# A change to a kernel

A Trainium2 kernel in raw Bass. Each change is traced through the code before it is run; then its result is given, and at the end why.

## The inputs

From the reference program:

~~~python
kernel_name = 'mk_audio_tower_d1_tok_audfeat256_r4_8ae835'
~~~

The reference program's inputs, by name, type and shape:

~~~text
x: float32 [64, 64, 256]
L0_tok_w: float32 [1, 64]
L0_tok_b: float32 [1]
L0_attn_wq: float32 [1024, 64]
L0_attn_wkv: float32 [128, 64]
L0_attn_wo: float32 [64, 1024]
L0_attn_q_norm_w: float32 [64]
L0_attn_k_norm_w: float32 [64]
L0_ffn_router_w: float32 [8, 64]
L0_ffn_w1: float32 [8, 64, 64]
L0_ffn_b1: float32 [8, 64]
L0_ffn_w2: float32 [8, 64, 64]
L0_ffn_b2: float32 [8, 64]
~~~

## The kernel

This version passes the check below. Parts that the changes do not touch are left out, as marked.

~~~python
from contextlib import ExitStack
import numpy as np
import concourse.bass as bass
from concourse import mybir
F32 = mybir.dt.float32
F32R = mybir.dt.float32r
I32 = mybir.dt.int32
ALU = mybir.AluOpType
ACT = mybir.ActivationFunctionType
AX = mybir.AxisListType.X
B, F, TIME, K = 64, 64, 256, 8
W = TIME // K
D = F
H = 16
E = 8
P = 128
NPAIR = H // 2
HALVES = 2
RB = B // HALVES
NT = RB * W // P
TOK = NT * P
NJ = B // 2 // HALVES
EPS_LN = 1e-5
EPS_RMS = 1.1920929e-07
NEG = -1e30
RSQRT_MAGIC = 0x5F3759DF
SEG = [(0, NT), (NT, NT // 2), (NT + NT // 2, NT // 2)]
GPSIMD_SUMS = [(2,), (1, 2, 3)]
SQ_RING = 4
PROB_RING = 4
WARM_UP = 22
C_ID, C_COS, C_SIN, C_MASK, C_ROW, C_SELC, C_ONES, C_IDX, C_END = np.cumsum(
    [0, P, D, D, W, 32, (E // 2) * P, NPAIR * 32, E]).tolist()
def shape_constants():
    c = np.zeros((P, C_END), np.float32)
    p = np.arange(P)
    c[:, C_ID:C_COS] = np.eye(P)
    freqs = np.float32(10000.0) ** (np.float32(-2.0) * np.arange(D // 2, dtype=np.float32) / np.float32(D))
    theta = np.arange(W, dtype=np.float32)[:, None] * freqs[None, :].astype(np.float32)
    cos, sin = np.cos(theta).astype(np.float32), np.sin(theta).astype(np.float32)
    c[:, C_COS:C_SIN] = np.repeat(cos, 2, axis=1)[p % W]
    c[:, C_SIN:C_MASK] = (np.repeat(sin, 2, axis=1) * np.tile([-1.0, 1.0], D // 2))[p % W]
    c[:, C_MASK:C_ROW] = np.where(np.arange(W)[None, :] <= (p % W)[:, None], 0.0, NEG)
    q = np.arange(32)
    c[:, C_ROW:C_SELC] = (p[:, None] % 64) == (32 * (q // 16) + q % 16)[None, :]
    for pr in range(E // 2):
        for e2 in range(2):
            rows = [r for r in range(2 * E) if r % E == 2 * pr + e2]
            c[rows, C_SELC + pr * P + 64 * e2:C_SELC + pr * P + 64 * e2 + 64] = 1.0
    for pair in range(NPAIR):
        for h2 in range(2):
            c[64 * h2:64 * h2 + 64, C_ONES + pair * 32 + 2 * pair + h2] = 1.0
    c[:, C_IDX:C_END] = (E - np.arange(E))[None, :]
    rot = np.zeros((P, W, P), np.float32)
    for h2 in range(2):
        for i in range(D // 2):
            a, b = 64 * h2 + 2 * i, 64 * h2 + 2 * i + 1
            rot[a, :, a], rot[b, :, b] = cos[:, i], cos[:, i]
            rot[b, :, a], rot[a, :, b] = -sin[:, i], sin[:, i]
    return c, rot.reshape(P, W * P)
def pe_order():
    jobs = []
    def add(region, *key):
        jobs.append((key, region))
    turn = [0]
    def add01(*key):
        add("P%d" % (turn[0] % 2), *key)
        turn[0] += 1
    def squares(hf, pairs):
        for p in pairs:
            add("", "squares", hf, p)
    def attention(hf, extra, between={}):
        for T in range(NT + 4):
            if T < NT:
                add01("S", hf, T)
            if 3 <= T < NT + 3:
                add("B4", "PT", hf, T - 3)
            for f in between.get(T, []):
                f()
# ... lines 80 to 85 left out
    def one(region, *key):
        return lambda: add(region, *key)
# ... lines 88 to 181 left out
def audio_tower(nc, x, tok_w_t, tok_b, wq_t, wkv_t, wo_t, q_norm_w, k_norm_w, router_t, w1_t, b1_t, w2, b2,
                const, rot, out):
    jobs = pe_order()
    region_of, use_of, uses = {}, {}, {}
# ... lines 186 to 188 left out
    with ExitStack() as ctx:
        def sb(name, shape, dt=F32):
            return ctx.enter_context(nc.sbuf_tensor(name, shape, dt))
        def sem(name):
            return ctx.enter_context(nc.semaphore(name))
        ps = {r: ctx.enter_context(nc.psum_tensor("ps_" + r, [P, 1024], F32)) for r in ("P0", "P1", "P2")}
        ps |= {r: ctx.enter_context(nc.psum_tensor("ps_" + r, [P, 512], F32)) for r in ("B4", "B5")}
        filled = {r: sem("filled_" + r) for r in ps}
        freed = {r: sem("freed_" + r) for r in ps}
        qr_sb = sb("qr_sb", [P, RB, NPAIR, W])
        raw = qr_sb[:, :, :, :].rearrange("p b a t -> p (b a t)")
        wq_raw, wkv_raw, w1_raw, router_raw = (raw[:, a:b] for a, b in ((0, 1024), (1024, 1152), (1152, 1664), (1664, 1672)))
        cst = sb("cst", [P, C_END])
        ident = cst[:, C_ID:C_COS]
        rot_sb = sb("rot_sb", [P, W, P])
        w2_sb = sb("w2_sb", [P, E // 2, D])
# ... lines 205 to 215 left out
        w1s = sb("w1s", [P, 2, E * D], F32R)
        woT = sb("woT", [P, NPAIR, D])
        row_sel = sb("row_sel", [P, 32, D], F32R)
        expert_sel = sb("expert_sel", [P, E // 2, P], F32R)
        x_sb = sb("x_sb", [P, HALVES * NJ, TIME])
# ... lines 221 to 227 left out
        KEYS = (RB + 1) * 2 * W
# ... lines 229 to 232 left out
        after_prod = prod[:, :, :].rearrange("p r n -> p (r n)")
        probT = after_prod[:, 0:1024].rearrange("p (r q g n) -> p r q g n", r=2, q=2, g=2)
        h2_sb = after_prod[:, 1024:2048].rearrange("p (n f) -> p n f", f=D)
        gateT = row_sel[:, :, :].rearrange("p a f -> p (a f)")
        h_sb = sb("h_sb", [P, HALVES * NT, D])
        ktmp = sb("ktmp", [P, 2, NT, D])
        key_tmp = sb("key_tmp", [P, NT, D])
        ln_sb = sb("ln_sb", [P, NT, 2, D])
        stat = sb("stat", [P, 8, NT])
        xs = sb("xs", [P, TOK], F32R)
        kv_sb = sb("kv_sb", [P, NT, P])
        kn = sb("kn", [P, NT, 2, D])
        q_sb = sb("q_sb", [P, NPAIR, TOK])
        o_sb = q_sb
        sq_sb = sb("sq_sb", [P, SQ_RING, TOK])
        ssq_sb = sb("ssq_sb", [P, 256])
        prob = sq_sb[:, 0:2, :].rearrange("p q n -> p (q n)").rearrange("p (r g j h s) -> p r g j h s", r=PROB_RING, g=2, j=4, h=2)
        rq = sb("rq", [P, HALVES, NT, 2, 4, 2])
        row_stat = sb("row_stat", [P, PROB_RING, 3, 16])
        ln2_sb = ln_sb
        xs2 = xs
        rt = sb("rt", [P, 8, NT, E])
        r1 = sb("r1", [P, 6, NT])
        gate = sb("gate", [P, HALVES * NT, 2 * E], F32R)
        hid = rot_sb[:, :, :].rearrange("p t m -> p (t m)").rearrange("p (r n) -> p r n", r=E // 2)
        z_sb = after_x[:, 7104:7616]
        s_cst, s_rot, s_tokw, s_tokb, s_wq, s_wsm, s_w1, s_wff, s_wo, s_out = (
            sem(n) for n in ("cst_in", "rot_in", "tokw_in", "tokb_in", "wq_in", "wsmall_in", "w1_in", "wffn_in", "wo_in", "out_stored"))
        s_x = [[sem(f"x_in{h}{g}") for g in range(2)] for h in range(HALVES)]
        names = ("wz_zero zeros_ready zeroed weights_hi weights_ready row_selectors expert_selectors dve_link score_shift pool_exp pool_w_ready pooled pooled_p "
                 "ln_ready xs_hi kn_ready values_in q_squared q_squared_p squares_used keys_rotated pool_link scales scales_moved masked logits_ready prob_exp "
                 "prob_sums prob_ready ln2_ready xs2_hi gate_exp gate_ready").split()
        S = {n: sem(n) for n in names}
        block = ctx.enter_context(nc.Block())
        def wait_filled(eng, *key):
            r = region_of[key]
            eng.wait_ge(filled[r], use_of[key])
            return ps[r]
        def is_freed(*key):
            return freed[region_of[key]]
        def wait_freed(eng, *key):
            eng.wait_ge(freed[region_of[key]], use_of[key])
        def gate_cols(s):
            return P * SEG[s][0]
        def hidden(s):
            t0, nt = SEG[s]
            if s == 1:
                return sq_sb[:, 2:4, :].rearrange("p q n -> p (q n)").rearrange("p (r n) -> p r n", r=E // 2)
            return hid[:, :, P * (t0 % NT):P * (t0 % NT + nt)]
        def move_scales(copy, hf):
            yv = rq_stat[:, 1, :].rearrange("p (n g a h) -> p n g a h", n=NT, g=2, a=4)
            for j4 in range(4):
                for a in range(4):
                    last = copy(rq[32 * a:32 * a + 32, hf, :, :, j4, :], yv[32 * j4:32 * j4 + 32, :, :, a, :])
            return last
        def rotated(k):
            return qr_sb[:, :, :, 4 * k:4 * k + 4].rearrange("p b a t -> p t a b")
        def square_slot_free(eng, hf, p):
            if p >= SQ_RING:
                eng.wait_ge(S["squares_used"], (NPAIR - 1) * hf + p - SQ_RING + 1)
            elif hf:
                wait_filled(eng, "PT", 0, NT - 1)
        @block.sync
        def _(sp):
            xv = x.rearrange("(j c) f t -> (c f) j t", c=2)
            for hf in range(HALVES):
                if hf:
                    sp.wait_ge(s_x[0][0], 16)
                for g in range(2):
                    j = NJ * hf + 8 * g
                    sp.dma_start(x_sb[:, j:j + 8, :], xv[:, j:j + 8, :]).then_inc(s_x[hf][g], 16)
                    if j == 0:
                        sp.wait_ge(S["wz_zero"], 1)
                        sp.dma_start(wz[64:128, 31:32], tok_w_t).then_inc(s_tokw, 16)
            sp.dma_start(w1_raw[0:64, :], w1_t).then_inc(s_w1, 16)
            sp.dma_start(w1_raw[64:128, :], w1_t).then_inc(s_w1, 16)
            sp.dma_start(rot_sb[:, :, :], rot.rearrange("p (t m) -> p t m", t=W)).then_inc(s_rot, 16)
            sp.dma_start(w2_sb[:, :, :], w2.rearrange("(a e) f m -> (e f) a m", e=2)).then_inc(s_wff, 16)
            sp.dma_start(b1_sb[:, :], b1_t).then_inc(s_wff, 16)
            sp.dma_start(woT[:, :, :], wo_t.rearrange("p (a m) -> p a m", a=NPAIR)).then_inc(s_wo, 16)
            sp.wait_ge(S["zeroed"], 1)
            sp.dma_start(b2_sb[0:E, :], b2).then_inc(s_wff, 16)
            sp.dma_start(b2_sb[E:2 * E, :], b2).then_inc(s_wff, 16)
            for s, (t0, nt) in enumerate(SEG):
                wait_freed(sp, "zT", s)
                sp.dma_start(out[:, t0:t0 + nt, :], h2_sb[:, t0:t0 + nt, :]).then_inc(s_out, 16)
            sp.wait_ge(s_out, 16 * len(SEG))
        @block.gpsimd
        def _(pool):
            def rows(n):
                return prob[:, n % PROB_RING, :, :, :, :].rearrange("p g j h s -> p (g j h) s")
            def scale(hf, T):
                n = NT * hf + T
                pool.wait_ge(S["masked"], n + 1)
                link(nc.gpsimd.tensor_tensor(rows(n), rows(n), row_stat[:, n % PROB_RING, 0, :].unsqueeze(2).to_broadcast([P, 16, W]),
                                             ALU.subtract))
                pool.wait_ge(S["scales_moved"], hf + 1)
                r = rq[:, hf, T, :, :, :].rearrange("p g j h -> p (g j h)")
                nc.gpsimd.tensor_tensor(rows(n), rows(n), r.unsqueeze(2).to_broadcast([P, 16, W]),
                                        ALU.mult).then_inc(S["logits_ready"], 1)
            def normalise(hf, T):
                n = NT * hf + T
                pool.wait_ge(S["prob_sums"], n + 1)
                nc.gpsimd.tensor_tensor(rows(n), rows(n), row_stat[:, n % PROB_RING, 2, :].unsqueeze(2).to_broadcast([P, 16, W]),
                                        ALU.mult).then_inc(S["prob_ready"], 1)
            nc.gpsimd.memset(wz[:, :], 0.0).then_inc(S["wz_zero"], 1)
            nc.gpsimd.memset(zeros[:, :], 0.0).then_inc(S["zeros_ready"], 1)
            nc.gpsimd.memset(b2_sb[:, :], 0.0).then_inc(S["zeroed"], 1)
            def squares(hf, p):
                wait_freed(pool, "A", hf, 0, p // 2)
                square_slot_free(pool, hf, p)
                nc.gpsimd.tensor_tensor(sq_sb[:, p % SQ_RING, 0:512], q_sb[:, p, 0:512], q_sb[:, p, 0:512],
                                        ALU.mult).then_inc(S["q_squared_p"], 1)
            steps = [0]
            def link(ins):
                steps[0] += 1
                ins.then_inc(S["pool_link"], 1)
                pool.wait_ge(S["pool_link"], steps[0])
            def rope(hf):
# ... lines 352 to 354 left out
                k, b = kv_sb[:, :, 0:D], key_tmp[:, :, :]
                cos, sin = (cst[:, o:o + D].unsqueeze(1).to_broadcast([P, NT, D]) for o in (C_COS, C_SIN))
                kp, bp, sp_ = (a.rearrange("p n (i c) -> p n i c", c=2) for a in (k, b, sin))
                for c in range(2):
# ... lines 359 to 362 left out
            def lo_part(parts, raw_w):
                nc.gpsimd.tensor_tensor(parts[:, 1, :], raw_w, parts[:, 0, :].bitcast(F32), ALU.subtract)\
                    .then_inc(S["weights_ready"], 1)
            def window_sum(hf, i):
                n = 4 * hf + i
                wait_freed(pool, "wb", hf, i)
                v = prod[:, n % 2, :].rearrange("p (w k) -> p w k", k=K)
                add_ = nc.gpsimd.tensor_tensor
                link(add_(v[:, :, 0:4], v[:, :, 0:4], v[:, :, 4:8], ALU.add))
                link(add_(v[:, :, 0:2], v[:, :, 0:2], v[:, :, 2:4], ALU.add))
                if hf:
                    wait_filled(pool, "hT", 1)
                add_(pooledT[:, 4 * W * i:4 * W * (i + 1)].unsqueeze(2), v[:, :, 0:1], v[:, :, 1:2], ALU.add)\
                    .then_inc(S["pooled_p"], 1)
            pool.wait_ge(S["weights_hi"], 1)
# ... lines 378 to 381 left out
            lo_part(routerT, router_raw)
            pool.wait_ge(s_w1, 32)
            link(nc.gpsimd.tensor_copy(w1s[:, 0, :], w1_raw))
            lo_part(w1s, w1_raw)
            pool.wait_ge(s_cst, 16)
            for p in range(4):
                squares(0, p)
            wait_freed(pool, "wb", 0, 3)
            nc.gpsimd.memset(key_block[:, :, :], 0.0).then_inc(S["zeroed"], 1)
            rope(0)
            for p in range(4, NPAIR):
                squares(0, p)
            for i in range(1, 4):
                window_sum(1, i)
            nc.gpsimd.memset(value_block[:, :, :], 0.0).then_inc(S["zeroed"], 1)
            for hf in range(HALVES):
                if hf:
                    for p in range(NPAIR):
                        squares(hf, p)
                for T in range(NT + 1):
                    if T < NT:
                        scale(hf, T)
                    if T >= 1:
                        normalise(hf, T - 1)
                if hf == 0:
                    rope(1)
                    wait_filled(pool, "wb", 1, 3)
                    nc.gpsimd.memset(gateT[:, :].bitcast(F32), 0.0).then_inc(S["zeroed"], 1)
        @block.scalar
        def _(act):
            act.wait_ge(S["wz_zero"], 1)
            act.dma_start(wz[0:64, 30:31], tok_w_t).then_inc(s_tokw, 16)
            act.dma_start(tokb_sb[:, :], tok_b.rearrange("(a o) -> a o", a=1).to_broadcast([P, 1])).then_inc(s_tokb, 16)
            act.dma_start(cst[:, :], const).then_inc(s_cst, 16)
            act.wait_ge(S["zeros_ready"], 1)
            nc.scalar.activation(first_exp[:, :], zeros[:, 0:1], ACT.Exp)
            for c in range(2):
                r = slice(D * c, D * c + D)
                act.dma_start(wq_raw[r, :], wq_t).then_inc(s_wq, 16)
                act.dma_start(wkv_raw[r, :], wkv_t).then_inc(s_wsm, 16)
                act.dma_start(router_raw[r, :], router_t).then_inc(s_wsm, 16)
            act.dma_start(norm_w[:, 0, :], q_norm_w.rearrange("(a d) -> a d", a=1).to_broadcast([P, D])).then_inc(s_wsm, 16)
            act.dma_start(norm_w[:, 1, :], k_norm_w.rearrange("(a d) -> a d", a=1).to_broadcast([P, D])).then_inc(s_wsm, 16)
            def copy(o, i):
                return nc.scalar.activation(o, i, ACT.Copy)
            def pool_exp(hf):
                r = slice(64 * hf, 64 * hf + 64)
                act.wait_ge(S["score_shift"], hf + 1)
                nc.scalar.activation(pool_w[r, :], score_sb[r, :], ACT.Exp).then_inc(S["pool_exp"], 1)
            def h_out(q):
                t = wait_filled(act, "hT", q)
                copy(h_sb[:, 4 * q:4 * q + 4, :], t[:, 0:256].rearrange("p (n f) -> p n f", f=D)).then_inc(is_freed("hT", q), 1)
            def xs_hi(q):
                t = wait_filled(act, "xT", q)
                if q >= 2:
                    wait_filled(act, "A", 0, 1, 3)
                    wait_filled(act, "kv", 1)
                copy(xs[:, 512 * (q % 2):512 * (q % 2) + 512], t[:, :]).then_inc(S["xs_hi"], 1)
            def kv_out(q):
                t = wait_filled(act, "kv", q)
                if q == 2:
                    act.wait_ge(S["values_in"], 4)
                copy(kv_sb[:, 4 * (q % 2):4 * (q % 2) + 4, :], t[:, 0:512].rearrange("p (n f) -> p n f", f=P))\
                    .then_inc(is_freed("kv", q), 1)
            def keys_in(hf):
                t = wait_filled(act, "KT", hf)
                act.wait_ge(S["zeroed"], 2)
                if hf:
                    wait_filled(act, "S", 0, NT - 1)
                for h2 in range(2):
                    r = slice(64 * h2, 64 * h2 + 64)
                    i = copy(key_block[r, 0:RB, W * h2:W * h2 + W], t[r, :].rearrange("p (b s) -> p b s", s=W))
                i.then_inc(is_freed("KT", hf), 1)
            def q_out(hf, c, q):
                t = wait_filled(act, "A", hf, c, q)
                if hf and q == 0:
                    wait_filled(act, "OP", c)
                copy(q_sb[:, 2 * q:2 * q + 2, 512 * c:512 * c + 512], t[:, :].rearrange("p (a n) -> p a n", a=2))\
                    .then_inc(is_freed("A", hf, c, q), 1)
            def q_square(hf, p):
                wait_freed(act, "A", hf, 1, p // 2)
                square_slot_free(act, hf, p)
                nc.scalar.activation(sq_sb[:, p % SQ_RING, 512:1024], q_sb[:, p, 512:1024],
                                     ACT.Square).then_inc(S["q_squared"], 1)
            def qr_out(hf, k):
                t = wait_filled(act, "D", hf, k)
                if k == 0 and hf:
                    wait_filled(act, "S", 0, NT - 1)
                elif k == 0:
                    act.wait_ge(S["weights_ready"], 4)
                copy(rotated(k), t[:, :].rearrange("p (t a b) -> p t a b", t=4, a=NPAIR)).then_inc(is_freed("D", hf, k), 1)
            def values_in(hf, j4):
                wait_freed(act, "kv", 2 * hf)
# ... lines 475 to 480 left out
                for h2 in range(2):
                    q = 2 * (j4 % 2) + h2
                    i = copy(vb[32 * q:32 * q + 32, :, j4, D * h2:D * h2 + D], kv_sb[32 * j4:32 * j4 + 32, :, D:2 * D])
                i.then_inc(S["values_in"], 1)
            def exp_out(hf, T):
                n = NT * hf + T
                act.wait_ge(S["logits_ready"], n + 1)
                e = prob[:, n % PROB_RING, :, :, :, :].rearrange("p g j h s -> p (g j h s)")
                nc.scalar.activation(e, e, ACT.Exp).then_inc(S["prob_exp"], 1)
            def attended_out(hf, T):
                t = wait_filled(act, "PV", hf, T)
                if T == 0:
                    wait_filled(act, "D", hf, 7)
                copy(o_sb[:, :, P * T:P * T + P].rearrange("p a (j t) -> p j a t", j=4),
                     t[:, :].rearrange("p (j a t) -> p j a t", j=4, a=NPAIR)).then_inc(is_freed("PV", hf, T), 1)
            def probT_out(hf, T):
                t = wait_filled(act, "PT", hf, T)
                copy(probT[:, T % 2, :, :, :], t[:, :].rearrange("p (g r n) -> p r g n", g=2, r=2))\
                    .then_inc(is_freed("PT", hf, T), 1)
            def attn(hf, extra):
                for T in range(NT + 4):
                    if 3 <= T < NT + 3:
                        probT_out(hf, T - 3)
                    if T >= 4:
                        attended_out(hf, T - 4)
                    if T < NT:
                        exp_out(hf, T)
                    for f in extra.get(T, []):
                        f()
            def y_out(q):
                t = wait_filled(act, "OP", q)
                o = 256 * (q % 2)
                copy(y_sb[:, o:o + 256], t[:, 0:256]).then_inc(is_freed("OP", q), 1)
            def xs2_hi(s):
                t0, nt = SEG[s]
                t = wait_filled(act, "x2T", s)
                if s == 0:
                    wait_filled(act, "A", 1, 1, 3)
                    wait_filled(act, "kv", 3)
                elif s == 1:
                    wait_filled(act, "L1", 0, 3)
                    wait_filled(act, "lg", 0)
                copy(xs2[:, P * (t0 % NT):P * (t0 % NT + nt)], t[:, 0:P * nt]).then_inc(S["xs2_hi"], 1)
            def gate_exp(s):
                nt = SEG[s][1]
                wait_freed(act, "lg", s)
                nc.scalar.activation(rt[:, 0, 0:nt, :], rt[:, 0, 0:nt, :], ACT.Exp).then_inc(S["gate_exp"], 1)
            def gateT_out(s):
                t0, nt = SEG[s]
                t = wait_filled(act, "cT", s)
                act.wait_ge(S["zeroed"], 4)
                copy(gateT[0:2 * E, gate_cols(s):gate_cols(s) + P * nt], t[0:2 * E, 0:P * nt]).then_inc(is_freed("cT", s), 1)
            def gelu(s):
                t0, nt = SEG[s]
                if s == 0:
                    act.wait_ge(s_wff, 64)
                if s != 1:
                    wait_filled(act, *(("L2", 0) if s else ("D", 1, 7)))
                for i in range(nt // 2):
                    t = wait_filled(act, "L1", s, i)
                    n = 8 // nt
                    for a in range(n):
                        pr = n * i + a
                        ins = nc.scalar.activation(hidden(s)[:, pr, :],
                                                   t[:, P * nt * a:P * nt * (a + 1)], ACT.Gelu, bias=b1_sb[:, pr:pr + 1])
                    ins.then_inc(is_freed("L1", s, i), 1)
            def z_out(s):
                n = 64 * SEG[s][1]
                o = 256 * (s == 2)
                t = wait_filled(act, "L2", s)
                if s:
                    wait_filled(act, "zT", 0)
                copy(z_sb[:, o:o + n], t[:, 0:n]).then_inc(is_freed("L2", s), 1)
            def rotated_out(hf):
                for p in range(4):
                    q_square(hf, p)
                qr_out(hf, 0)
                if hf:
                    keys_in(hf)
                    qr_out(hf, 1)
                for p in range(4, NPAIR):
                    q_square(hf, p)
                if hf == 0:
                    qr_out(hf, 1)
                qr_out(hf, 2)
            act.wait_ge(s_cst, 16)
            copy(row_sel[:, :, :], cst[:, C_ROW:C_SELC].unsqueeze(2).to_broadcast([P, 32, D])).then_inc(S["row_selectors"], 1)
            pool_exp(0)
            act.wait_ge(s_wq, 32)
            copy(wqT[:, 0, :], wq_raw).then_inc(S["weights_hi"], 1)
            h_out(0)
            xs_hi(0)
            act.wait_ge(s_wsm, 16 * 6)
            copy(wkvT[:, 0, :], wkv_raw).then_inc(S["weights_hi"], 1)
            copy(routerT[:, 0, :], router_raw).then_inc(S["weights_hi"], 1)
            q_out(0, 0, 0)
            h_out(1)
            for q in range(1, 4):
                q_out(0, 0, q)
            xs_hi(1)
            kv_out(0)
            q_out(0, 1, 0)
            kv_out(1)
            pool_exp(1)
            for q in range(1, 4):
                q_out(0, 1, q)
            rotated_out(0)
            for k in range(3, 6):
                qr_out(0, k)
            h_out(2)
            keys_in(0)
            qr_out(0, 6)
            h_out(3)
            qr_out(0, 7)
            act.wait_ge(S["scales"], 1)
            move_scales(copy, 0).then_inc(S["scales_moved"], 1)
            for j4 in range(4):
                values_in(0, j4)
# ... lines 599 to 623 left out
            z_out(0)
            gelu(2)
            gateT_out(2)
            z_out(1)
            z_out(2)
        @block.vector
        def _(dve):
            chain = [0]
            def link(ins):
                chain[0] += 1
                ins.then_inc(S["dve_link"], 1)
                dve.wait_ge(S["dve_link"], chain[0])
            tt, ts, red, stt = (nc.vector.tensor_tensor, nc.vector.tensor_scalar, nc.vector.tensor_reduce,
                                nc.vector.scalar_tensor_tensor)
            def bc(a, n):
                return a.unsqueeze(len(a.shape)).to_broadcast([*a.shape, n])
            def rsqrt(y, v, t):
                link(ts(t.bitcast(I32), v.bitcast(I32), 1, None, ALU.logical_shift_right))
                link(ts(y.bitcast(I32), t.bitcast(I32), -1.0, float(RSQRT_MAGIC), ALU.mult, ALU.add))
                for step in range(3):
                    link(tt(t, y, y, ALU.mult))
                    link(stt(out=t, in0=t, scalar=-0.5, in1=v, op0=ALU.mult, op1=ALU.mult))
                    last = stt(out=y, in0=t, scalar=1.5, in1=y, op0=ALU.add, op1=ALU.mult)
                    if step < 2:
                        link(last)
                return last
            def expert_selectors():
                dve.wait_ge(s_cst, 16)
                nc.vector.tensor_copy(expert_sel[:, :, :], cst[:, C_SELC:C_ONES].rearrange("p (a n) -> p a n", n=P))\
                    .then_inc(S["expert_selectors"], 1)
            def key_gains():
                dve.wait_ge(s_wsm, 16 * 6)
                link(stt(out=key_gain[:, :], in0=norm_w[:, 0, :], scalar=float(D) ** -0.5, in1=norm_w[:, 1, :],
                         op0=ALU.mult, op1=ALU.mult))
            def pool_softmax(hf):
                r = slice(64 * hf, 64 * hf + 64)
                t = wait_filled(dve, "score", hf)
                sc, pw = score_sb[r, :], pool_w[r, :]
                mx, sm, inv = (win_stat[r, i, :] for i in range(3))
                dve.wait_ge(s_tokb, 16)
                ts(sc, t[r, 0:TIME], tokb_sb[r, :], None, ALU.add).then_inc(is_freed("score", hf), 1)
                wait_freed(dve, "score", hf)
                v = sc.rearrange("p (w k) -> p w k", k=K)
                link(red(mx, v, AX, ALU.max))
                tt(v, v, bc(mx, K), ALU.subtract).then_inc(S["score_shift"], 1)
                dve.wait_ge(S["pool_exp"], hf + 1)
                v = pw.rearrange("p (w k) -> p w k", k=K)
                link(red(sm, v, AX, ALU.add))
                link(nc.vector.reciprocal(inv, sm))
                link(tt(v, v, bc(inv, K), ALU.mult))
                other = slice(64 - 64 * hf, 128 - 64 * hf)
                link(nc.vector.tensor_copy(pool_ws[r, hf, :], pw))
                tt(pool_ws[other, hf, :], pw, pool_ws[r, hf, :].bitcast(F32), ALU.subtract)\
                    .then_inc(S["pool_w_ready"], 1)
# ... lines 678 to 694 left out
            def layernorm(o, h, nt):
                sm, ss, v, y, t = (stat[:, i, 0:nt] for i in range(5))
                dev, sqd = ktmp[:, 0, 0:nt, :], ktmp[:, 1, 0:nt, :]
                link(red(sm, h, AX, ALU.add))
                link(stt(out=dev, in0=bc(sm, D), scalar=-1.0 / D, in1=h, op0=ALU.mult, op1=ALU.add))
                link(tt(sqd, dev, dev, ALU.mult))
                link(red(ss, sqd, AX, ALU.add))
                link(ts(v, ss, 1.0 / D, EPS_LN, ALU.mult, ALU.add))
                link(rsqrt(y, v, t))
                d2 = dev.unsqueeze(2).to_broadcast([P, nt, 2, D])
                y2 = y.unsqueeze(2).unsqueeze(3).to_broadcast([P, nt, 2, D])
                return tt(o, d2, y2, ALU.mult)
            def ln1(q, nq):
                for i in range(q, q + nq):
                    wait_freed(dve, "hT", i)
                if q == 2:
                    wait_filled(dve, "xT", 1)
                c = 4 * (q % 2)
                layernorm(ln_sb[:, c:c + 4 * nq, :, :], h_sb[:, 4 * q:4 * (q + nq), :], 4 * nq).then_inc(S["ln_ready"], nq)
            def xs_lo(q):
                t = wait_filled(dve, "xT", q)
                dve.wait_ge(S["xs_hi"], q + 1)
                o = xs[64:128, 512 * (q % 2):512 * (q % 2) + 512]
                tt(o, t[64:128, :], o.bitcast(F32), ALU.subtract).then_inc(is_freed("xT", q), 1)
            def keys(hf):
# ... lines 720 to 722 left out
                link(ts(v, ss, 1.0 / D, EPS_RMS, ALU.mult, ALU.add))
                link(rsqrt(y, v, t))
                a = ktmp[:, 0, :, :]
                link(tt(a, kv_sb[:, :, 0:D], bc(y, D), ALU.mult))
                if hf:
                    wait_filled(dve, "KT", 0)
                g = key_gain[:, :].unsqueeze(1).unsqueeze(1).to_broadcast([P, NT, 2, D])
                tt(kn[:, :, :, :], a.unsqueeze(2).to_broadcast([P, NT, 2, D]), g, ALU.mult)\
                    .then_inc(S["kn_ready"], 1)
            def ssq_out(hf):
                t = wait_filled(dve, "ss", hf)
                nc.vector.tensor_copy(ssq_sb[:, :], t[:, 0:256]).then_inc(is_freed("ss", hf), 1)
            def query_scales(hf):
                t = wait_filled(dve, "ssT", hf)
                v, y, tmp = (rq_stat[:, i, :] for i in range(3))
                tv = t[:, 0:256].rearrange("p (i c h) -> p c i h", i=2, c=4)[:, :, :, 0:H]
                ts(v.rearrange("p (c i h) -> p c i h", c=4, i=2), tv, 1.0 / D, EPS_RMS, ALU.mult, ALU.add)\
                    .then_inc(is_freed("ssT", hf), 1)
                wait_freed(dve, "ssT", hf)
                rsqrt(y, v, tmp).then_inc(S["scales"], 1)
                dve.wait_ge(S["scales"], hf + 1)
                if hf:
                    move_scales(nc.vector.tensor_copy, hf).then_inc(S["scales_moved"], 1)
            def mask(hf, T):
                n = NT * hf + T
                t = wait_filled(dve, "S", hf, T)
                if n >= PROB_RING:
                    m = n - PROB_RING
                    wait_filled(dve, "PT", m // NT, m % NT)
                e16 = prob[:, n % PROB_RING, :, :, :, :].rearrange("p g j h s -> p (g j) h s")
                sv = t[:, :].rearrange("p (n x) -> p n x", x=P)[:, :, 0:2 * W].rearrange("p n (h s) -> p n h s", h=2)
                m = cst[:, C_MASK:C_ROW].unsqueeze(1).unsqueeze(1).to_broadcast([P, 8, 2, W])
                tt(e16, sv, m, ALU.add).then_inc(is_freed("S", hf, T), 1)
                wait_freed(dve, "S", hf, T)
                e = prob[:, n % PROB_RING, :, :, :, :].rearrange("p g j h s -> p (g j h) s")
                red(row_stat[:, n % PROB_RING, 0, :], e, AX, ALU.max).then_inc(S["masked"], 1)
            def sums(hf, T):
                n = NT * hf + T
                dve.wait_ge(S["prob_exp"], n + 1)
                e = prob[:, n % PROB_RING, :, :, :, :].rearrange("p g j h s -> p (g j h) s")
                link(red(row_stat[:, n % PROB_RING, 1, :], e, AX, ALU.add))
                nc.vector.reciprocal(row_stat[:, n % PROB_RING, 2, :], row_stat[:, n % PROB_RING, 1, :])\
                    .then_inc(S["prob_sums"], 1)
            def attn(hf, extra):
                for T in range(NT + 1):
                    if T < NT:
                        mask(hf, T)
                    if T >= 1:
                        sums(hf, T - 1)
                    for f in extra.get(T, []):
                        f()
            def ln2(s):
                t0, nt = SEG[s]
                for q in range(t0 // 4, (t0 + nt) // 4):
                    t = wait_filled(dve, "yT", q)
                    tv = t[:, 0:256].rearrange("p (i c m) -> p c i m", c=2, m=D)
                    h, h2 = (b[:, 4 * q:4 * q + 4, :].rearrange("p (c i) m -> p c i m", c=2) for b in (h_sb, h2_sb))
                    tt(h2, tv, h, ALU.add).then_inc(is_freed("yT", q), 1)
                    wait_freed(dve, "yT", q)
                h2 = h2_sb[:, t0:t0 + nt, :]
                wait_filled(dve, *(("x2T", 0) if s else ("xT", 3)))
                o = ln2_sb[:, t0 % NT:t0 % NT + nt, :, :]
                layernorm(o, h2, nt).then_inc(S["ln2_ready"], 1)
                dve.wait_ge(S["ln2_ready"], s + 1)
                link(tt(h2, h2, o[:, :, 0, :], ALU.add))
            def xs2_lo(s):
                t0, nt = SEG[s]
                t = wait_filled(dve, "x2T", s)
                dve.wait_ge(S["xs2_hi"], s + 1)
                o = xs2[64:128, P * (t0 % NT):P * (t0 % NT + nt)]
                tt(o, t[64:128, 0:P * nt], o.bitcast(F32), ALU.subtract).then_inc(is_freed("x2T", s), 1)
            def router(s):
                nt = SEG[s][1]
                t = wait_filled(dve, "lg", s)
                lg = t[:, 0:nt * E].rearrange("p (n e) -> p n e", e=E)
                m0 = r1[:, 0, 0:nt]
                link(red(m0, lg, AX, ALU.max))
                tt(rt[:, 0, 0:nt, :], lg, bc(m0, E), ALU.subtract).then_inc(is_freed("lg", s), 1)
            def top2(s):
                t0, nt = SEG[s]
                p_, e1, o1, p2, e2, o2, cc = (rt[:, i, 0:nt, :] for i in range(7))
                sm, m1, m2, x1, dn = (r1[:, i, 0:nt] for i in range(1, 6))
                idx = cst[:, C_IDX:C_END].unsqueeze(1).to_broadcast([P, nt, E])
                dve.wait_ge(S["gate_exp"], s + 1)
                red(sm, p_, AX, ALU.add)
                def largest(q, m, eq, o):
                    link(red(m, q, AX, ALU.max))
                    link(tt(eq, q, bc(m, E), ALU.is_equal))
                    link(tt(eq, eq, idx, ALU.mult))
                    link(red(x1, eq, AX, ALU.max))
                    link(tt(o, eq, bc(x1, E), ALU.is_equal))
                largest(p_, m1, e1, o1)
                link(stt(out=p2, in0=o1, scalar=-4.0, in1=p_, op0=ALU.mult, op1=ALU.add))
                largest(p2, m2, e2, o2)
                link(tt(cc, o1, o2, ALU.add))
                link(tt(cc, cc, p_, ALU.mult))
                link(tt(m1, m1, m2, ALU.add))
                link(stt(out=sm, in0=sm, scalar=1e-12, in1=m1, op0=ALU.mult, op1=ALU.max))
                link(nc.vector.reciprocal(dn, sm))
                link(tt(cc, cc, bc(dn, E), ALU.mult))
                g = gate[:, t0:t0 + nt, :]
                link(nc.vector.tensor_copy(g[:, :, 0:E], cc))
                tt(g[:, :, E:2 * E], cc, g[:, :, 0:E].bitcast(F32), ALU.subtract).then_inc(S["gate_ready"], 1)
            def gate_hidden(s, i):
                t0, nt = SEG[s]
                n = 8 // nt
                wait_freed(dve, "L1", s, i)
                t = wait_filled(dve, "cb", s, i)
                h = hidden(s)[:, n * i:n * (i + 1), :]
                tt(h, t[:, :].rearrange("p (a n) -> p a n", a=n), h, ALU.mult).then_inc(is_freed("cb", s, i), 1)
            def finish(s):
                t0, nt = SEG[s]
                t = wait_filled(dve, "zT", s)
                tv = t[:, 0:64 * nt].rearrange("p (i c m) -> p c i m", c=2, m=D)
                r = h2_sb[:, t0:t0 + nt, :].rearrange("p (c i) m -> p c i m", c=2)
                tt(r, tv, r, ALU.add).then_inc(is_freed("zT", s), 1)
# ... lines 839 to 885 left out
        def _(pe):
            mm, turn = nc.tensor.matmul, nc.tensor.transpose
            def claim(*key):
                r = region_of[key]
                if use_of[key] > 1:
                    pe.wait_ge(freed[r], use_of[key] - 1)
                return ps[r]
            def done(ins, *key):
                ins.then_inc(filled[region_of[key]], 1)
            def warm_up():
                pe.wait_ge(S["zeros_ready"], 1)
                for _ in range(WARM_UP):
                    mm(ps["B4"][0:64, 0:64], zeros[:, :], zeros[:, :], start=True, stop=True)
            def score(hf):
                pe.wait_ge(s_tokw, 32)
                o = claim("score", hf)
                for g in range(2):
                    pe.wait_ge(s_x[hf][g], 16)
                    for jj in range(8):
                        i = mm(o[64 * hf + 32 * g:64 * hf + 32 * g + 32, 0:TIME], wz[:, 30 - 2 * jj:62 - 2 * jj],
                               x_sb[:, NJ * hf + 8 * g + jj, :], start=jj == 0, stop=jj == 7)
                done(i, "score", hf)
            def wb(hf, q):
                pe.wait_ge(S["row_selectors"], 1)
                pe.wait_ge(S["pool_w_ready"], hf + 1)
                o = claim("wb", hf, q)
                for j in range(4):
                    jj = 4 * q + j
                    i = mm(o[:, TIME * j:TIME * (j + 1)], row_sel[:, 2 * jj:2 * jj + 2, :].rearrange("p a f -> p (a f)"),
                           pool_ws[:, hf, :], start=True, stop=True)
                done(i, "wb", hf, q)
            def hT(q):
                by_pool = sum(m % 4 in GPSIMD_SUMS[m // 4] for m in range(2 * q + 2))
                pe.wait_ge(S["pooled"], 2 * q + 2 - by_pool)
                if by_pool:
                    pe.wait_ge(S["pooled_p"], by_pool)
                o = claim("hT", q)
                for j in range(2):
                    c = P * (2 * (q % 2) + j)
                    i = turn(o[:, P * j:P * j + P], pooledT[:, c:c + P], ident)
                done(i, "hT", q)
            def xT(q):
                pe.wait_ge(S["ln_ready"], q + 1)
                o = claim("xT", q)
                for T in range(4):
                    i = turn(o[:, P * T:P * T + P], ln_sb[:, 4 * (q % 2) + T, :, :].rearrange("p c d -> p (c d)"), ident)
                done(i, "xT", q)
            def kv(q):
                wait_freed(pe, "xT", q)
                pe.wait_ge(S["weights_ready"], 2)
                o = claim("kv", q)
                for T in range(4):
                    x_ = xs[:, 512 * (q % 2) + P * T:512 * (q % 2) + P * T + P]
                    for part in range(2):
                        i = mm(o[:, P * T:P * T + P], x_, wkvT[:, part, :], start=part == 0, stop=part == 1)
                done(i, "kv", q)
            def A(hf, c, q):
                pe.wait_ge(S["weights_ready"], 1)
                wait_freed(pe, "xT", 2 * hf + c)
                o = claim("A", hf, c, q)
                for a in range(2):
                    p = 2 * q + a
                    for part in range(2):
                        i = mm(o[:, 512 * a:512 * a + 512], wqT[:, part, P * p:P * p + P], xs[:, 512 * c:512 * c + 512],
                               start=part == 0, stop=part == 1)
                done(i, "A", hf, c, q)
            def KT(hf):
                pe.wait_ge(S["kn_ready"], hf + 1)
                o = claim("KT", hf)
                for T in range(NT):
                    i = turn(o[:, P * T:P * T + P], kn[:, T, :, :].rearrange("p c d -> p (c d)"), ident)
                done(i, "KT", hf)
            def square_sums(hf, p):
                pe.wait_ge(S["q_squared_p"], NPAIR * hf + p + 1)
                pe.wait_ge(S["q_squared"], NPAIR * hf + p + 1)
                o = claim("ss", hf) if p == 0 else ps[region_of["ss", hf]]
                for c in range(4):
                    i = mm(o[32 * c:32 * c + 32, 0:256], cst[:, C_ONES + 32 * p:C_ONES + 32 * p + 32],
                           sq_sb[:, p % SQ_RING, 256 * c:256 * c + 256], start=p == 0, stop=p == NPAIR - 1)
                if p < NPAIR - 1:
                    i.then_inc(S["squares_used"], 1)
                else:
                    done(i, "ss", hf)
            def ssT(hf):
                wait_freed(pe, "ss", hf)
                o = claim("ssT", hf)
                for j in range(2):
                    i = turn(o[:, P * j:P * j + P], ssq_sb[:, P * j:P * j + P], ident)
                done(i, "ssT", hf)
            def Dj(hf, k):
                pe.wait_ge(s_rot, 16)
                if k == 0:
                    wait_freed(pe, "A", hf, 1, 2)
                    wait_freed(pe, "A", hf, 1, 3)
                o = claim("D", hf, k)
                qv = q_sb[:, :, :].rearrange("p a (b t) -> p a b t", t=W)
                for t in range(4):
                    i = mm(o[:, 256 * t:256 * t + 256], rot_sb[:, 4 * k + t, :], qv[:, :, :, 4 * k + t],
                           start=True, stop=True)
                done(i, "D", hf, k)
# ... lines 986 to 998 left out
            def PT(hf, T):
                n = NT * hf + T
                pe.wait_ge(S["prob_ready"], n + 1)
                o = claim("PT", hf, T)
                for g in range(2):
                    for r in range(2):
                        c = P * (2 * g + r)
                        i = turn(o[:, c:c + P], prob[:, n % PROB_RING, g, 2 * r:2 * r + 2, :, :].rearrange("p j h s -> p (j h s)"),
                                 ident)
                done(i, "PT", hf, T)
            def PV(hf, T):
                n = NT * hf + T
                wait_freed(pe, "PT", hf, T)
                pe.wait_ge(S["values_in"], 4 * (hf + 1))
                o = claim("PV", hf, T)
                for j4 in range(4):
                    i = mm(o[:, 256 * j4:256 * j4 + 256], value_block[:, 4 * T + j4, :],
                           probT[:, n % 2, j4 // 2, :, :].rearrange("p g n -> p (g n)"), start=True, stop=True)
                done(i, "PV", hf, T)
            def OP(q):
                wait_freed(pe, "PV", q // 2, 4 * (q % 2) + 3)
                pe.wait_ge(s_wo, 16)
                o = claim("OP", q)
                for a in range(NPAIR):
                    for c in range(2):
                        x0 = 512 * (q % 2) + 256 * c
                        i = mm(o[64 * c:64 * c + 64, 0:256], woT[:, a, :], o_sb[:, a, x0:x0 + 256],
                               start=a == 0, stop=a == NPAIR - 1)
                done(i, "OP", q)
            def turned(src, x0, n, src_key, *key):
                wait_freed(pe, *src_key)
                o = claim(*key)
                for j in range(n):
                    i = turn(o[:, P * j:P * j + P], src[:, x0 + P * j:x0 + P * j + P], ident)
                done(i, *key)
            def x2T(s):
                t0, nt = SEG[s]
                pe.wait_ge(S["ln2_ready"], s + 1)
                o = claim("x2T", s)
                for T in range(nt):
                    i = turn(o[:, P * T:P * T + P], ln2_sb[:, t0 % NT + T, :, :].rearrange("p c d -> p (c d)"), ident)
                done(i, "x2T", s)
            def lg(s):
                t0, nt = SEG[s]
                wait_freed(pe, "x2T", s)
                o = claim("lg", s)
                for T in range(nt):
                    c = P * (t0 % NT + T)
                    for part in range(2):
                        i = mm(o[:, E * T:E * T + E], xs2[:, c:c + P], routerT[:, part, :],
                               start=part == 0, stop=part == 1)
                done(i, "lg", s)
            def cT(s):
                t0, nt = SEG[s]
                pe.wait_ge(S["gate_ready"], s + 1)
                o = claim("cT", s)
                for T in range(nt):
                    i = turn(o[0:2 * E, P * T:P * T + P], gate[:, t0 + T, :].bitcast(F32), ident)
                done(i, "cT", s)
            def L1(s, i):
                t0, nt = SEG[s]
                wait_freed(pe, "x2T", s)
                pe.wait_ge(S["weights_ready"], 4)
                o = claim("L1", s, i)
                for c in range(2):
                    pr, x0 = (i, 512 * c) if nt == 8 else (2 * i + c, P * (t0 % NT))
                    for part in range(2):
                        ins = mm(o[:, 512 * c:512 * c + 512], w1s[:, part, P * pr:P * pr + P],
                                 xs2[:, x0:x0 + 512], start=part == 0, stop=part == 1)
                done(ins, "L1", s, i)
            def cb(s, i):
                t0, nt = SEG[s]
                pe.wait_ge(S["expert_selectors"], 1)
                wait_freed(pe, "cT", s)
                o = claim("cb", s, i)
                for c in range(2):
                    pr, x0 = (i, 512 * c) if nt == 8 else (2 * i + c, gate_cols(s))
                    ins = mm(o[:, 512 * c:512 * c + 512], expert_sel[:, pr, :], gateT[:, x0:x0 + 512], start=True, stop=True)
                done(ins, "cb", s, i)
            def L2(s):
                pe.wait_ge(s_wff, 64)
                o = claim("L2", s)
                n = 64 * SEG[s][1]
                g0 = gate_cols(s)
                for c in range(2):
                    mm(o[64 * c:64 * c + 64, 0:n], b2_sb[:, :], gateT[:, g0 + n * c:g0 + n * (c + 1)].bitcast(F32),
                       start=True, stop=False)
                second_layer(o, s, 0)
                second_layer(o, s, 1)
            def L2_end(s):
                o = ps[region_of["L2", s]]
                second_layer(o, s, 2)
                done(second_layer(o, s, 3), "L2", s)
            def second_layer(o, s, pr):
                n = 64 * SEG[s][1]
                wait_freed(pe, "cb", s, pr * SEG[s][1] // 8)
                for c in range(2):
                    i = mm(o[64 * c:64 * c + 64, 0:n], w2_sb[:, pr, :], hidden(s)[:, pr, n * c:n * (c + 1)],
                           start=False, stop=pr == 3)
                return i
            run = {"score": score, "wb": wb, "hT": hT, "xT": xT, "kv": kv, "A": A,
                   "KT": KT, "ss": lambda hf: None, "squares": square_sums, "ssT": ssT, "D": Dj, "S": Sj, "PT": PT, "PV": PV, "OP": OP,
                   "yT": lambda q: turned(y_sb, 256 * (q % 2), 2, ("OP", q), "yT", q), "x2T": x2T, "lg": lg, "cT": cT, "L1": L1,
                   "cb": cb, "L2": L2, "L2_end": L2_end, "zT": lambda s: turned(z_sb, 256 * (s == 2), SEG[s][1] // 2, ("L2", s), "zT", s)}
# ... lines 1103 to 1105 left out
def kernel(**inputs):
    import concourse.bacc as bacc
    from concourse.bass_utils import run_bass_kernel_spmd
    nc = bacc.Bacc("TRN2", target_bir_lowering=False, num_devices=1)
    a = {name.removeprefix("L0_"): np.asarray(v) for name, v in inputs.items()}
    const, rot = shape_constants()
    arrays = {
        "x": a["x"], "tok_w_t": a["tok_w"].T, "tok_b": a["tok_b"], "wq_t": a["attn_wq"].T, "wkv_t": a["attn_wkv"].T,
        "wo_t": a["attn_wo"].reshape(D, NPAIR, P).transpose(2, 1, 0).reshape(P, NPAIR * D),
        "q_norm_w": a["attn_q_norm_w"], "k_norm_w": a["attn_k_norm_w"], "router_t": a["ffn_router_w"].T,
        "w1_t": a["ffn_w1"].transpose(1, 0, 2).reshape(D, E * D),
        "b1_t": a["ffn_b1"].reshape(E // 2, P).T, "w2": a["ffn_w2"], "b2": a["ffn_b2"], "const": const, "rot": rot}
    arrays = {name: np.ascontiguousarray(v) for name, v in arrays.items()}
    args = [nc.dram_tensor(name, v.shape, mybir.dt.from_np(v.dtype), kind="ExternalInput").ap()
            for name, v in arrays.items()]
    args.append(nc.dram_tensor("out", (P, HALVES * NT, F), F32, kind="ExternalOutput").ap())
    audio_tower(nc, *args)
    out = run_bass_kernel_spmd(nc, [arrays], core_ids=[0]).results[0]["out"]
    return np.ascontiguousarray(out.reshape(4, W, B // 8, 2, F).transpose(2, 0, 3, 1, 4)).reshape(B, W, F)
~~~

## The check

Each version is built for the chip and then run in the instruction-level simulator with its race detector on. The run must end, and the outputs must be finite and agree with the reference within bounds. A version can fail by a data race, a semaphore race, a deadlock, NaN or inf, wrong values, a read of memory that it has not written, or a refusal by the build. The simulator fills memory that was never written with NaN and refuses most reads of bytes that still belong to an earlier tile.

## Change 1, to the kernel above

~~~diff
--- before.py
+++ after.py
@@ -29,8 +29,8 @@
 SQ_RING = 4
 PROB_RING = 4
 WARM_UP = 22
-C_ID, C_COS, C_SIN, C_MASK, C_ROW, C_SELC, C_ONES, C_IDX, C_END = np.cumsum(
-    [0, P, D, D, W, 32, (E // 2) * P, NPAIR * 32, E]).tolist()
+C_ID, C_COS, C_SIN, C_MASK, C_SELC, C_ONES, C_IDX, C_ROW, C_END = np.cumsum(
+    [0, P, D, D, W, (E // 2) * P, NPAIR * 32, E, 32]).tolist()
 def shape_constants():
     c = np.zeros((P, C_END), np.float32)
     p = np.arange(P)
@@ -40,9 +40,9 @@
     cos, sin = np.cos(theta).astype(np.float32), np.sin(theta).astype(np.float32)
     c[:, C_COS:C_SIN] = np.repeat(cos, 2, axis=1)[p % W]
     c[:, C_SIN:C_MASK] = (np.repeat(sin, 2, axis=1) * np.tile([-1.0, 1.0], D // 2))[p % W]
-    c[:, C_MASK:C_ROW] = np.where(np.arange(W)[None, :] <= (p % W)[:, None], 0.0, NEG)
+    c[:, C_MASK:C_SELC] = np.where(np.arange(W)[None, :] <= (p % W)[:, None], 0.0, NEG)
     q = np.arange(32)
-    c[:, C_ROW:C_SELC] = (p[:, None] % 64) == (32 * (q // 16) + q % 16)[None, :]
+    c[:, C_ROW:C_END] = (p[:, None] % 64) == (32 * (q // 16) + q % 16)[None, :]
     for pr in range(E // 2):
         for e2 in range(2):
             rows = [r for r in range(2 * E) if r % E == 2 * pr + e2]
@@ -50,7 +50,7 @@
     for pair in range(NPAIR):
         for h2 in range(2):
             c[64 * h2:64 * h2 + 64, C_ONES + pair * 32 + 2 * pair + h2] = 1.0
-    c[:, C_IDX:C_END] = (E - np.arange(E))[None, :]
+    c[:, C_IDX:C_ROW] = (E - np.arange(E))[None, :]
     rot = np.zeros((P, W, P), np.float32)
     for h2 in range(2):
         for i in range(D // 2):
@@ -256,8 +256,8 @@
         gate = sb("gate", [P, HALVES * NT, 2 * E], F32R)
         hid = rot_sb[:, :, :].rearrange("p t m -> p (t m)").rearrange("p (r n) -> p r n", r=E // 2)
         z_sb = after_x[:, 7104:7616]
-        s_cst, s_rot, s_tokw, s_tokb, s_wq, s_wsm, s_w1, s_wff, s_wo, s_out = (
-            sem(n) for n in ("cst_in", "rot_in", "tokw_in", "tokb_in", "wq_in", "wsmall_in", "w1_in", "wffn_in", "wo_in", "out_stored"))
+        s_row, s_cst, s_rot, s_tokw, s_tokb, s_wq, s_wsm, s_w1, s_wff, s_wo, s_out = (
+            sem(n) for n in ("row_in", "cst_in", "rot_in", "tokw_in", "tokb_in", "wq_in", "wsmall_in", "w1_in", "wffn_in", "wo_in", "out_stored"))
         s_x = [[sem(f"x_in{h}{g}") for g in range(2)] for h in range(HALVES)]
         names = ("wz_zero zeros_ready zeroed weights_hi weights_ready row_selectors expert_selectors dve_link score_shift pool_exp pool_w_ready pooled pooled_p "
                  "ln_ready xs_hi kn_ready values_in q_squared q_squared_p squares_used keys_rotated pool_link scales scales_moved masked logits_ready prob_exp "
@@ -409,10 +409,11 @@
                     nc.gpsimd.memset(gateT[:, :].bitcast(F32), 0.0).then_inc(S["zeroed"], 1)
         @block.scalar
         def _(act):
+            act.dma_start(cst[:, C_ROW:C_END], const[:, C_ROW:C_END]).then_inc(s_row, 16)
             act.wait_ge(S["wz_zero"], 1)
             act.dma_start(wz[0:64, 30:31], tok_w_t).then_inc(s_tokw, 16)
             act.dma_start(tokb_sb[:, :], tok_b.rearrange("(a o) -> a o", a=1).to_broadcast([P, 1])).then_inc(s_tokb, 16)
-            act.dma_start(cst[:, :], const).then_inc(s_cst, 16)
+            act.dma_start(cst[:, 0:C_ROW], const[:, 0:C_ROW]).then_inc(s_cst, 16)
             act.wait_ge(S["zeros_ready"], 1)
             nc.scalar.activation(first_exp[:, :], zeros[:, 0:1], ACT.Exp)
             for c in range(2):
@@ -563,8 +564,6 @@
                 if hf == 0:
                     qr_out(hf, 1)
                 qr_out(hf, 2)
-            act.wait_ge(s_cst, 16)
-            copy(row_sel[:, :, :], cst[:, C_ROW:C_SELC].unsqueeze(2).to_broadcast([P, 32, D])).then_inc(S["row_selectors"], 1)
             pool_exp(0)
             act.wait_ge(s_wq, 32)
             copy(wqT[:, 0, :], wq_raw).then_inc(S["weights_hi"], 1)
@@ -647,6 +646,8 @@
                     if step < 2:
                         link(last)
                 return last
+            dve.wait_ge(s_row, 16)
+            nc.vector.tensor_copy(row_sel[:, :, :], bc(cst[:, C_ROW:C_END], D)).then_inc(S["row_selectors"], 1)
             def expert_selectors():
                 dve.wait_ge(s_cst, 16)
                 nc.vector.tensor_copy(expert_sel[:, :, :], cst[:, C_SELC:C_ONES].rearrange("p (a n) -> p a n", n=P))\
@@ -751,7 +752,7 @@
                     wait_filled(dve, "PT", m // NT, m % NT)
                 e16 = prob[:, n % PROB_RING, :, :, :, :].rearrange("p g j h s -> p (g j) h s")
                 sv = t[:, :].rearrange("p (n x) -> p n x", x=P)[:, :, 0:2 * W].rearrange("p n (h s) -> p n h s", h=2)
-                m = cst[:, C_MASK:C_ROW].unsqueeze(1).unsqueeze(1).to_broadcast([P, 8, 2, W])
+                m = cst[:, C_MASK:C_SELC].unsqueeze(1).unsqueeze(1).to_broadcast([P, 8, 2, W])
                 tt(e16, sv, m, ALU.add).then_inc(is_freed("S", hf, T), 1)
                 wait_freed(dve, "S", hf, T)
                 e = prob[:, n % PROB_RING, :, :, :, :].rearrange("p g j h s -> p (g j h) s")
@@ -802,7 +803,7 @@
                 t0, nt = SEG[s]
                 p_, e1, o1, p2, e2, o2, cc = (rt[:, i, 0:nt, :] for i in range(7))
                 sm, m1, m2, x1, dn = (r1[:, i, 0:nt] for i in range(1, 6))
-                idx = cst[:, C_IDX:C_END].unsqueeze(1).to_broadcast([P, nt, E])
+                idx = cst[:, C_IDX:C_ROW].unsqueeze(1).to_broadcast([P, nt, E])
                 dve.wait_ge(S["gate_exp"], s + 1)
                 red(sm, p_, AX, ALU.add)
                 def largest(q, m, eq, o):
~~~

### Trace

1. The hunks in order.
   - Constants: the `C_ROW` block (32 columns) moves to the end of `cst`.
   - Fills: mask, row and index columns take the new bounds.
   - Semaphores: `s_row` is added, in a list of eleven names and eleven strings.
   - Scalar queue: one DMA of `cst` becomes two, the row columns on `s_row` first, the rest on `s_cst`.
   - Scalar body: `act.wait_ge(s_cst, 16)` and the copy into `row_sel` go.
   - Vector body: a wait on `s_row` and a `tensor_copy` into `row_sel` with the `row_selectors` increment come in.
   - `mask` and `top2`: new slice bounds.

2. Layout. The cumulative sum of 0, 128, 64, 64, 32, 512, 256, 8, 32 gives ID 0, COS 128, SIN 192, MASK 256, SELC 288, ONES 800, IDX 1056, ROW 1064, END 1096. The slices are MASK:SELC 32 wide, SELC:ONES 512, IDX:ROW 8, ROW:END 32. `C_ONES + pair * 32` runs from 800 to 1056. Each width matches its use, the total is unchanged, and no stale bound appears in the printed lines.

3. The two DMAs. `cst[:, C_ROW:C_END]` writes columns 1064..1095 and `cst[:, 0:C_ROW]` writes 0..1063, on all 128 partitions. The destinations are disjoint, so their completion order does not matter for the bytes. Each semaphore has one DMA adding 16, and each wait is for 16, so neither wait can be met by the other transfer's increments. The row DMA needs no earlier wait, because it writes a fresh tensor and reads an input.

4. The new copy. `bc(cst[:, C_ROW:C_END], D)` unsqueezes [128, 32] at axis 2 and broadcasts it to [128, 32, 64]. The output is `row_sel`, [128, 32, 64] in F32R. VectorE may read and write SBUF, and `expert_selectors` already converts F32 to F32R with the same instruction. The wait on `s_row` stands directly in front. Operand legality closes.

5. Does moving the producer of `row_sel` create a cycle? The copy is the first Vector instruction, and it waits only on a DMA issued first on the Scalar queue. `wb` waits on `row_selectors` for 1, and the copy supplies that 1. `pool_exp(0)` waits for `score_shift`, which Vector raises after `score(0)`; that matmul does not use `row_sel`. No cycle appears.

6. Later reuse of `row_sel` as `gateT`: Pool clears it after `wait_filled(pool, "wb", 1, 3)`. The last `wb` matmul is thereby complete, and every `wb` waited on `row_selectors`. Copy, matmul and memset stay ordered with the new producer.

7. What went with the removed wait? The old Scalar copy raised `row_selectors` only after `s_cst` reached 16. Tensor waits on it in `wb`: `pe.wait_ge(S["row_selectors"], 1)`. So every Tensor instruction after the first `wb` used to be ordered behind the whole `cst` transfer. `pool_exp(0)` was also behind it, and so was `pool_w_ready`. After the change `row_selectors` proves only columns 1064..1095.

8. Who reads other columns of `cst`?
   - Scalar's only printed read of `cst` was the removed copy.
   - Pool has its own `pool.wait_ge(s_cst, 16)` before its first `squares`, and `rope(0)` follows that.
   - `square_sums` reads columns 800..1055 after `q_squared_p`, which Pool raises behind that wait, so it is covered.
   - Tensor transposes read `ident`, columns 0..127, beginning with `hT`.

9. Trace `hT(0)`. For m = 0 and 1, `GPSIMD_SUMS[0]` is `(2,)`, so `by_pool` is 0. The wait is `pooled` for 2, with no `pooled_p` wait. Then comes `turn(o[:, P * j:P * j + P], pooledT[:, c:c + P], ident)`. Nothing in `hT` names `s_cst`. Its predecessors are `score(0)` (waits on `s_tokw` and `s_x`), `wb(0, q)` (waits on `row_selectors`, `pool_w_ready` and region counts) and the Vector sums behind `pooled`.

10. Does the chain behind `pooled` carry `s_cst`? `pool_softmax(0)` waits on the filled score, `s_tokb` and `pool_exp`. `pool_exp(0)` on Scalar now has only `wz_zero`, `zeros_ready` and `score_shift` before it. `s_tokb` is a separate DMA issued ahead of the `cst` one on the same queue. Its finishing proves nothing about the `cst` one: the Trainium skill's page on DMA says completion is not FIFO per issuing engine, and only the full count shows that a transfer's data landed. So this printed chain never reaches `s_cst`.

11. Can another path close it? `expert_selectors` holds `dve.wait_ge(s_cst, 16)`. If Vector runs it before the sums that raise `pooled`, `hT(0)` is ordered. Its call lies in the omitted lines, as does `pool_sum`, so its position is not shown. Its only printed consumer is `cb`, late in the feed-forward part, so nothing printed requires an early call. For m = 2 and 3, `hT(1)` has `by_pool` = 1, with `pooled_p` raised by a Pool sum of half 0. The Pool call for that sum is not printed, and the printed Pool `s_cst` wait is not shown ahead of it.

12. A middle trip and the last. `xT(0)` waits on `ln_ready`, a product of `hT(0)`. By `ssT(0)` the squares have passed Pool's `s_cst` wait, so Tensor reads from there on, including `KT` if issued later and the final `zT(2)`, are ordered. The exposed reads are those of `hT(0)`.

13. Would the unordered read be unwritten memory first? Columns 0..127 are being written by a DMA that nothing printed orders with the read. Whether the bytes have landed depends on timing. The conflict between DMA write and TensorE read is a race whatever the timing.

14. Weighing. Layout, DMAs, new copy and semaphore counts all close. The riskiest access is the `ident` read in `hT(0)`. Its former cover was `row_selectors` standing behind `s_cst`, and the printed lines replace it with nothing. Only an early, unseen call of `expert_selectors` could close it. The forecast is a data race on `cst` between its main DMA and the first transposes, with a pass left possible by that call.

Verdict before the run: it fails with a data race (chance of passing: 37 in 100).

### Result

The version failed with a data race.

~~~text
RaceCondition: Single-core race (core 0)
READ(cst) without proper synchronization with prior op WRITE(cst) that updates cst_in to 16, but this READ only waited on cst_in >= 0. The prior op is SDMA packets on HWDGE queue of Activation (qActDynamicHW) engines 0,1,2,3,4,5,6,7,8,9,10,11,12,13,14,15 (#3 on engine 0).
Prior Instruction I-306 : ACT DMACopy out=[dt.float32@cst_set:[[1096, 128], [1, 1064]]] in=[dt.float32@const_set:[[1096, 128], [1, 1064]]] queue=qActDynamicHW mode=Copy oob_is_err=True cce_op=AluOpType.bypass single_packet=False ant_dge_precooked=True  update:S[cst_in]+=16
Current Instruction I-1506 :  PE Matmult wait:S[pooled]>=2 out=[dt.float32@ps_B4_set:[[512, 128], [1, 128]]] in=[dt.float32@cst_set:[[1096, 128], [1, 128]], dt.float32@pooledT_set:[[512, 128], [1, 128]]] start_tensor_calc=True stop_tensor_calc=True is_transpose=True tile_size=(128, 128) tile_position=(0, 0) 
~~~

## Trying a fix

Steps 9 and 14 found it: I-1506, with columns 0..127 of `cst` and `S[pooled]>=2`, is the `ident` transpose of `hT(0)`; I-306 is the 1064-column DMA on `cst_in`. Tensor needs its own wait for 16, before its first `ident` read.

~~~diff
--- before.py
+++ after.py
@@ -918,4 +918,5 @@
             def hT(q):
                 by_pool = sum(m % 4 in GPSIMD_SUMS[m // 4] for m in range(2 * q + 2))
+                pe.wait_ge(s_cst, 16)
                 pe.wait_ge(S["pooled"], 2 * q + 2 - by_pool)
                 if by_pool:
~~~

One DMA alone raises `s_cst`, by 16, so the wait proves columns 0..1063 landed. Later Tensor reads of `cst` follow in queue order, and Vector's `mask` and `top2` follow Tensor's results. That DMA waits only on `wz_zero`, so no cycle arises, and no count changes. `row_sel` keeps its early producer. The remaining risk is a `cst` read or a lost ordering in the left-out lines. Chance of passing: 91 in 100.

The patched version passed the check.

The run confirms that the added wait in `hT` closes the race and leaves nothing the check reports, though the patched version was not run on a chip. It cures the fault and keeps both DMAs and Vector's copy. "Tensor needs its own wait" is too strong: `act.wait_ge(s_cst, 16)` before `pool_exp(0)` would also order the chain. The wait covers all 1064 columns of the transfer, though `hT(0)` reads only columns 0..127.

## Why change 1 failed

The rule is the one from the Trainium skill's DMA page in step 10: only the full count shows that a transfer's data landed. Before the change, Scalar's wait ahead of `row_selectors` and `pool_exp(0)` passed that order on to Tensor.

A chip could be harmed: a late transfer would give the transpose a partly written identity. How often it would be late was not run.

The trace in hindsight. Steps 7, 9 and 10 decided it, and their trace to `hT(0)` holds.

Step 11 rested on left-out lines, the place of the `expert_selectors` call and of the Vector sums behind `pooled`. The message settles it for `hT(0)`: no early call covered that read. Step 14's "Only" is too narrow: any other wait on `s_cst` in the left-out lines of that chain could also have closed the gap. Step 8 went through the readers of `cst` without the `mask` and `top2` reads. Both follow Tensor results, `mask` through `wait_filled(dve, "S", hf, T)`, and the patched version passed with no wait added to either. `xT(0)` stands behind the same wait, because Tensor issues it after `hT(0)`.

To carry over. When a DMA is split and a producer is moved to wait on only one part, list every reader of the other part and check that each still has a wait chain that proves that part landed. Include readers that were covered only through the moved producer's semaphore.
